# Graph attention layer with edge sorting, online softmax, ELU, residual and normalisation

A Trainium2 kernel in raw Bass, and a series of changes to it. Each change is traced through the code, then its result is given.

The vector engine counts edges per block of 128 receivers into `totals`, the tensor engine turns these counts into offsets, and the vector engine ranks every edge into `place` in four column segments. The scalar engine stages each segment's addresses and words, GPSIMD scatters them to DRAM, and the sorted list is loaded back into `words`. Then 452 chunks of 512 edges run in a pipeline: GPSIMD gathers sender rows, the tensor engine forms hidden values and sums, and the vector and scalar engines keep a running maximum and exponentials per block. ELU, the residual and the normalisation finish the output. Every order between engines, and most of the order within the vector engine, comes from counted semaphores; the assertions fix `T` at 1,612 and `NB` at 49.

## The inputs

The reference program's inputs, by name, type and shape:

~~~text
x: float32 [6250, 128]
src: int32 [206250]
dst: int32 [206250]
edge_attr_128: float32 [206250, 128]
L0_gnn_W_lin: float32 [128, 128]
L0_gnn_b_lin: float32 [128]
L0_gnn_W_att: float32 [256, 128]
L0_gnn_b_att: float32 [128]
L0_gnn_w_alpha: float32 [128, 1]
~~~

## The kernel

This version passes the check below.

~~~python
from contextlib import ExitStack
import concourse.bass as bass
from concourse import mybir
F32 = mybir.dt.float32
BF16 = mybir.dt.bfloat16
I32 = mybir.dt.int32
U16 = mybir.dt.uint16
ALU = mybir.AluOpType
ACT = mybir.ActivationFunctionType
AX_X = mybir.AxisListType.X
P = 128
BIG = float(2.0 ** 100)
PAD = 255
CAP = 60.0
EPS = 1e-5
SLOPE = 0.2
def gnn_kernel(nc, x, src, dst, w_lin, b_lin, w_att, b_att, w_alpha, out):
    N, F = x.shape
    E = src.shape[0]
    NB = -(-N // P)
    TAIL = N - (NB - 1) * P
    T = -(-E // P)
    FULL = E // T
    REST = E - FULL * T
    C = 4
    CHUNK = C * P
    NCH = (P * T) // CHUNK + NB
    AHEAD = 2
    U = 6
    W = (NCH + U) * C
    R = 2 * F + 1
    HALF = 13
    PAIRS = T // (2 * HALF)
    assert F == P and PAIRS * 2 * HALF == T and NCH == 452
    SEGS = [4, 10, 24, 24]
    assert sum(SEGS) == PAIRS
    seg_cols = [2 * HALF * n for n in SEGS]
    seg_from = [sum(seg_cols[:i]) for i in range(len(SEGS))]
    SEGMAX = max(seg_cols)
    table = nc.dram_tensor("qv_table", [NB * P, 2 * F], F32, kind="Internal").ap()
    sorted_list = nc.dram_tensor("sorted_list", [P * W, 1], I32, kind="Internal").ap()
    blocks_dram = nc.dram_tensor("chunk_blocks", [1, 4 * P], I32, kind="Internal").ap()
    with ExitStack() as ctx:
        def sb(name, shape, dt):
            return ctx.enter_context(nc.sbuf_tensor(name, shape, dt))
        def psum(name, shape, dt):
            return ctx.enter_context(nc.psum_tensor(name, shape, dt))
        def sem(name):
            return ctx.enter_context(nc.semaphore(name))
        identf = sb("identf", [P, P], F32)
        identb = sb("identb", [P, P], BF16)
        big_ident = sb("big_ident", [P, P], BF16)
        before = sb("before", [P, P], F32)
        onesf = sb("onesf", [P, P], F32)
        lane_i = sb("lane_i", [P, P], I32)
        lane = sb("lane", [P, P], BF16)
        bucket_i = sb("bucket_i", [P, NB], I32)
        bucket = sb("bucket", [P, NB], F32)
        pick = sb("pick", [2 * C, C, P], BF16)
        ones_row = sb("ones_row", [1, CHUNK], BF16)
        neg_big = sb("neg_big", [1, P], BF16)
        x_sb = sb("x_sb", [P, NB, F], F32)
        w3 = sb("w3", [P, 3 * F], F32)
        bias3 = sb("bias3", [1, 3 * F], F32)
        w_row = sb("w_row", [P, F], F32)
        x_turn = sb("x_turn", [P, 2, F], F32)
        xT = sb("xT", [P, 2, P], F32)
        qv_out = sb("qv_out", [P, 2, 2 * F], F32)
        parts_mem = sb("parts_mem", [P, NB * 3 * F], BF16)
        sums = sb("sums", [P, NB, F + 1], F32)
        peak = sb("peak", [P, NB], F32)
        recv = sb("recv", [P, T], I32)
        send = sb("send", [P, T], I32)
        word = sb("word", [P, T], I32)
        block_of = sb("block_of", [P, T], BF16)
        place = sb("place", [P, T], F32)
        addr = sb("addr", [P, T], I32)
        match = sb("match", [P, SEGMAX], BF16)
        count = sb("count", [P, SEGMAX], F32)
        totals = sb("totals", [P, NB], F32)
        run = sb("run", [P, NB], F32)
        nb_f = sb("nb_f", [P, NB], F32)
        nb_i = sb("nb_i", [P, NB], I32)
        ends = sb("ends", [P, NB], F32)
        chunk_i = sb("chunk_i", [P, 4], I32)
        chunk_no = sb("chunk_no", [P, 4], F32)
        passed = sb("passed", [P, 4, NB], F32)
        blk_f = sb("blk_f", [P, 4], F32)
        blk_i = sb("blk_i", [P, 4], I32)
        staged = sb("staged", [P, 2, 2, HALF], I32)
        words = sb("words", [P, W], I32)
        senders = sb("senders", [P, W], I32)
        lanes = sb("lanes", [P, W], BF16)
        blocks = sb("blocks", [1, 4 * P], I32)
        index = sb("index", [P, U, C], I32)
        rows = sb("rows", [P, U, C, R], F32)
        onehot = sb("onehot", [P, U, C, P], BF16)
        onehotT = sb("onehotT", [P, 3, CHUNK], BF16)
        leaky = sb("leaky", [P, CHUNK], F32)
        sloped = sb("sloped", [P, 2, CHUNK], F32)
        waste = sb("waste", [P, C, F], F32)
        logit = sb("logit", [P, 2, C], F32)
        logit_parts = sb("logit_parts", [P, 2, 2 * C], BF16)
        logitT = sb("logitT", [2 * C, 2, P], BF16)
        chunk_max = sb("chunk_max", [P, 1], F32)
        new_max = sb("new_max", [P, 1], F32)
        peak_hi = sb("peak_hi", [P, 3], BF16)
        peak_lo = sb("peak_lo", [P, 3], BF16)
        rounded = sb("rounded", [P, 1], F32)
        growth = sb("growth", [P, 2], F32)
        shrink = sb("shrink", [P, 2], F32)
        below = sb("below", [P, C], F32)
        capped = sb("capped", [P, 2, C], F32)
        weight = sb("weight", [P, 2, C], F32)
        weighted = sb("weighted", [P, 2, C, P], F32)
        recip = sb("recip", [P, NB], F32)
        stats = sb("stats", [P, NB, 6], F32)
        moments = sb("moments", [P, NB, 2], F32)
        onehotT_ps = psum("onehotT_ps", [P, 2, 2 * CHUNK], BF16)
        hidden_ps = psum("hidden_ps", [P, 2, CHUNK], F32)
        masked_ps = psum("masked_ps", [P, CHUNK], F32)
        sums_ps = psum("sums_ps", [P, CHUNK], F32)
        logitT_ps = psum("logitT_ps", [2 * C, 2 * CHUNK], BF16)
        peak_ps = psum("peak_ps", [P, 4, P], F32)
        turn_ps = (masked_ps, sums_ps)
        p_parts = parts_mem[:].rearrange("p (b s f) -> p b s f", s=3, f=F)
        elu_work = parts_mem[:].bitcast(F32)[:, 0:NB * F].rearrange("p (b f) -> p b f", f=F)
        p_f32 = sums[:, :, 0:F]
        filled = sem("filled")
        consts = sem("consts")
        consts_v = sem("consts_v")
        edges_in = sem("edges_in")
        x_in = sem("x_in")
        weights_in = sem("weights_in")
        prepared = sem("prepared")
        counted = sem("counted")
        totals_ps = sem("totals_ps")
        based = sem("based")
        ranked = sem("ranked")
        addressed = sem("addressed")
        seg_ready = sem("seg_ready")
        padded = sem("padded")
        scatter_staged = sem("scatter_staged")
        scattered = [sem("scattered0"), sem("scattered1")]
        blk_ready = sem("blk_ready")
        blk_stored = sem("blk_stored")
        blk_loaded = sem("blk_loaded")
        x_staged = sem("x_staged")
        xT_ps = sem("xT_ps")
        xT_ready = sem("xT_ready")
        pqv_ps = sem("pqv_ps")
        p_ready = sem("p_ready")
        qv_ready = sem("qv_ready")
        qv_stored = [sem("qv_stored0"), sem("qv_stored1")]
        words_in = sem("words_in")
        unpacked = sem("unpacked")
        split = sem("split")
        indexed = sem("indexed")
        gathered = [sem(f"gathered{r}") for r in range(U)]
        onehot_ready = sem("onehot_ready")
        onehotT_done = sem("onehotT_done")
        onehotT_ready = sem("onehotT_ready")
        hidden_done = sem("hidden_done")
        sloped_ready = sem("sloped_ready")
        leaky_ready = sem("leaky_ready")
        logit_ready = sem("logit_ready")
        logit_hi_ready = sem("logit_hi_ready")
        logit_lo_ready = sem("logit_lo_ready")
        logitT_done = sem("logitT_done")
        logitT_ready = sem("logitT_ready")
        masked_done = sem("masked_done")
        chunk_max_ready = sem("chunk_max_ready")
        new_max_ready = sem("new_max_ready")
        peak_hi_ready = sem("peak_hi_ready")
        peak_lo_ready = sem("peak_lo_ready")
        rounded_ready = sem("rounded_ready")
        growth_ready = sem("growth_ready")
        peak_ready = sem("peak_ready")
        edge_peak_done = sem("edge_peak_done")
        below_ready = sem("below_ready")
        capped_ready = sem("capped_ready")
        weight_ready = sem("weight_ready")
        shrink_ready = sem("shrink_ready")
        weighted_ready = sem("weighted_ready")
        chunk_sums_done = sem("chunk_sums_done")
        sums_ready = sem("sums_ready")
        finish = sem("finish")
        exp_done = sem("exp_done")
        sqrt_done = sem("sqrt_done")
        normed = sem("normed")
        stored = sem("stored")
        BODIES = NCH // U
        PAIRS_X = NB // 2
        assert NB % 2 == 1
        def chunks(eng, step):
            for j in range(U):
                step(0, j)
            with eng.Fori(1, BODIES) as i:
                for j in range(U):
                    step(i, j)
            for j in range(NCH - BODIES * U):
                step(BODIES, j)
        def past(k, n):
            return not isinstance(k, int) or k >= n
        block = ctx.enter_context(nc.Block())
        @block.sync
        def _(sp):
            sp.wait_ge(filled, 4)
            for t, a in ((recv, src), (send, dst)):
                sp.dma_start(t[0:FULL, :], a[0:FULL * T].rearrange("(p c) -> p c", c=T)).then_inc(edges_in, 16)
                sp.dma_start(t[FULL:FULL + 1, 0:REST],
                             a[FULL * T:E].rearrange("(p c) -> p c", p=1)).then_inc(edges_in, 16)
            sp.dma_start(w3[:, 0:F], w_att[0:F, :]).then_inc(weights_in, 16)
            sp.dma_start(w3[:, F:2 * F], w_att[F:2 * F, :]).then_inc(weights_in, 16)
            sp.dma_start(w3[:, 2 * F:3 * F], w_lin).then_inc(weights_in, 16)
            sp.dma_start(bias3[0:1, 0:F], b_att.rearrange("(a d) -> a d", a=1)).then_inc(weights_in, 16)
            sp.dma_start(bias3[0:1, 2 * F:3 * F], b_lin.rearrange("(a d) -> a d", a=1)).then_inc(weights_in, 16)
            sp.dma_start(w_row[:], w_alpha.rearrange("d a -> a d").to_broadcast([P, F])).then_inc(weights_in, 16)
            sp.dma_start(x_sb[:, 0:NB - 1, :],
                         x[0:(NB - 1) * P, :].rearrange("(b p) f -> p b f", p=P)).then_inc(x_in, 16)
            sp.dma_start(x_sb[0:TAIL, NB - 1, :], x[(NB - 1) * P:N, :]).then_inc(x_in, 16)
            sp.wait_ge(filled, 5)
            sp.dma_start(sorted_list.rearrange("(p w) a -> p (w a)", w=W), words[:]).then_inc(padded, 16)
            def store_rows(b, j):
                sp.wait_ge(qv_ready, b + 1)
                sp.dma_start(table[bass.ds(b * P, P), :], qv_out[:, j, :]).then_inc(qv_stored[j], 16)
            with sp.Fori(0, PAIRS_X) as i:
                for j in (0, 1):
                    store_rows(i * 2 + j, j)
            store_rows(NB - 1, 0)
            sp.wait_ge(blk_ready, 1)
            sp.dma_start(blocks_dram.rearrange("a (p g) -> (a p) g", g=4), blk_i[:]).then_inc(blk_stored, 16)
            sp.wait_ge(blk_stored, 16)
            sp.dma_start(blocks[:], blocks_dram).then_inc(blk_loaded, 16)
            sp.wait_ge(scattered[0], 16 * HALF * PAIRS)
            sp.wait_ge(scattered[1], 16 * HALF * PAIRS)
            sp.dma_start(words[:], sorted_list.rearrange("(p w) a -> p (w a)", w=W)).then_inc(words_in, 16)
            sp.wait_ge(normed, NB)
            sp.dma_start(out[0:(NB - 1) * P, :].rearrange("(b p) f -> p b f", p=P),
                         x_sb[:, 0:NB - 1, :]).then_inc(stored, 16)
            sp.dma_start(out[(NB - 1) * P:N, :], x_sb[0:TAIL, NB - 1, :]).then_inc(stored, 16)
            sp.wait_ge(qv_stored[0], 16 * (PAIRS_X + 1))
            sp.wait_ge(qv_stored[1], 16 * PAIRS_X)
            sp.wait_ge(stored, 32)
        @block.gpsimd
        def _(pool):
            g = nc.gpsimd
            g.iota(lane_i[:], pattern=[[1, P]], base=0, channel_multiplier=0).then_inc(consts, 1)
            g.iota(bucket_i[:], pattern=[[1, NB]], base=0, channel_multiplier=0).then_inc(consts, 1)
            g.iota(chunk_i[:], pattern=[[1, 4]], base=0, channel_multiplier=4).then_inc(consts, 1)
            pool.wait_ge(filled, 10)
            for t, one in ((identf, 1.0), (identb, 1.0), (big_ident, BIG)):
                g.affine_select(out=t[:], in_=t[:], compare_op=ALU.not_equal, fill=one, base=0,
                                pattern=[[-1, P]], channel_multiplier=1).then_inc(consts, 1)
            g.affine_select(out=before[:], in_=before[:], compare_op=ALU.is_gt, fill=0.0, base=0,
                            pattern=[[1, P]], channel_multiplier=-1).then_inc(consts, 1)
            g.affine_select(out=pick[:], in_=pick[:], compare_op=ALU.not_equal, fill=1.0, base=0,
                            pattern=[[-1, C], [0, P]], channel_multiplier=1).then_inc(consts, 1)
            pool.wait_ge(consts, 8)
            g.affine_select(out=pick[:], in_=pick[:], compare_op=ALU.not_equal, fill=1.0, base=-C,
                            pattern=[[-1, C], [0, P]], channel_multiplier=1).then_inc(consts, 1)
            pool.wait_ge(padded, 16)
            with pool.Fori(0, PAIRS) as i:
                for h in (0, 1):
                    pool.wait_ge(scatter_staged, i * 2 + h + 1)
                    for c in range(HALF):
                        g.indirect_dma_start(
                            out=sorted_list, in_=staged[:, h, 1, c:c + 1], in_offset=None,
                            out_offset=bass.IndirectOffsetOnAxis(ap=staged[:, h, 0, c:c + 1], axis=0),
                        ).then_inc(scattered[h], 16)
            pool.wait_ge(qv_stored[0], 16 * (PAIRS_X + 1))
            pool.wait_ge(qv_stored[1], 16 * PAIRS_X)
            def gather(i, j):
                k = i * U + j
                pool.wait_ge(indexed, k + 1)
                if past(k, U):
                    pool.wait_ge(chunk_sums_done, k - U + 1)
                for c in range(C):
                    g.indirect_dma_start(
                        out=rows[:, j, c, 0:2 * F], out_offset=None, in_=table,
                        in_offset=bass.IndirectOffsetOnAxis(ap=index[:, j, c:c + 1], axis=0),
                    ).then_inc(gathered[j], 16)
            chunks(pool, gather)
            for k in range(NCH, NCH + AHEAD):
                gather(k // U, k % U)
        @block.scalar
        def _(act):
            a = nc.scalar
            act.wait_ge(x_in, 32)
            def stage_x(b, j):
                if past(b, 2):
                    act.wait_ge(xT_ps, b - 1)
                a.activation(x_turn[:, j, :], x_sb[:, bass.ds(b, 1), :].rearrange("p a f -> p (a f)"),
                             ACT.Copy).then_inc(x_staged, 1)
            def copy_xT(b, j):
                act.wait_ge(xT_ps, b + 1)
                a.activation(xT[:, j, :], turn_ps[j][:, 0:P], ACT.Copy).then_inc(xT_ready, 1)
            def copy_pqv(i, j):
                b = i * 2 + j
                act.wait_ge(pqv_ps, b + 1)
                a.activation(p_f32[:, bass.ds(b, 1), :].rearrange("p a f -> p (a f)"),
                             hidden_ps[:, j, 0:F], ACT.Copy).then_inc(p_ready, 1)
                if past(b, 2):
                    act.wait_ge(qv_stored[j], i * 16)
                a.activation(qv_out[:, j, :], hidden_ps[:, j, F:3 * F], ACT.Copy).then_inc(qv_ready, 1)
            def copy_pair(i):
                for j in (0, 1):
                    stage_x(i * 2 + j, j)
                for j in (0, 1):
                    copy_xT(i * 2 + j, j)
                for j in (0, 1):
                    copy_pqv(i, j)
            copy_pair(0)
            with act.Fori(1, PAIRS_X) as i:
                copy_pair(i)
            stage_x(NB - 1, 0)
            copy_xT(NB - 1, 0)
            copy_pqv(PAIRS_X, 0)
            def stage(i, h):
                if past(i, 1):
                    act.wait_ge(scattered[h], i * (16 * HALF))
                at = (i * 2 + h) * HALF
                a.activation(staged[:, h, 0, :], addr[:, bass.ds(at, HALF)], ACT.Copy)
                a.activation(staged[:, h, 1, :], word[:, bass.ds(at, HALF)], ACT.Copy).then_inc(scatter_staged, 1)
            done = 0
            for s, n in enumerate(SEGS):
                act.wait_ge(seg_ready, s + 1)
                if s == 0:
                    for h in (0, 1):
                        stage(0, h)
                with act.Fori(max(done, 1), done + n) as i:
                    for h in (0, 1):
                        stage(i, h)
                done += n
            def stage_index(k, r, rounds):
                if past(k, U):
                    act.wait_ge(gathered[r], rounds * (16 * C))
                a.activation(index[:, r, :], senders[:, bass.ds(k * C, C)], ACT.Copy).then_inc(indexed, 1)
            def copy_onehotT(k, j):
                act.wait_ge(onehotT_done, k + 1)
                if past(k, 3):
                    act.wait_ge(edge_peak_done, k - 2)
                a.activation(onehotT[:, j % 3, :], onehotT_ps[:, j % 2, 0:CHUNK], ACT.Copy).then_inc(onehotT_ready, 1)
            def slope(k, j):
                act.wait_ge(hidden_done, k + 1)
                if past(k, 2):
                    act.wait_ge(leaky_ready, k - 1)
                a.activation(sloped[:, j % 2, :], hidden_ps[:, j % 2, :], ACT.Copy, scale=SLOPE).then_inc(sloped_ready, 1)
            def copy_logitT(k, j):
                act.wait_ge(logitT_done, k + 1)
                if past(k, 2):
                    act.wait_ge(masked_done, k - 1)
                a.activation(logitT[:, j % 2, :], logitT_ps[:, 0:P], ACT.Copy).then_inc(logitT_ready, 1)
            def exponentials(k, j):
                act.wait_ge(growth_ready, k + 1)
                if past(k, 2):
                    act.wait_ge(sums_ready, k - 1)
                a.activation(shrink[:, j % 2:j % 2 + 1], growth[:, j % 2:j % 2 + 1], ACT.Exp).then_inc(shrink_ready, 1)
                act.wait_ge(capped_ready, k + 1)
                if past(k, 2):
                    act.wait_ge(weighted_ready, k - 1)
                a.activation(weight[:, j % 2, :], capped[:, j % 2, :], ACT.Exp).then_inc(weight_ready, 1)
            act.wait_ge(unpacked, 3)
            for k in range(U - 1):
                stage_index(k, k, 0)
            copy_onehotT(0, 0)
            copy_onehotT(1, 1)
            slope(0, 0)
            slope(1, 1)
            copy_logitT(0, 0)
            def step(i, j):
                k = i * U + j
                exponentials(k, j)
                copy_onehotT(k + 2, j + 2)
                slope(k + 2, j + 2)
                copy_logitT(k + 1, j + 1)
                stage_index(k + U - 1, (j + U - 1) % U, i + (j >= 1))
            chunks(act, step)
            act.wait_ge(finish, 4)
            a.activation(elu_work, elu_work, ACT.Exp).then_inc(exp_done, 1)
            act.wait_ge(finish, 9)
            a.activation(recip[:], recip[:], ACT.Sqrt).then_inc(sqrt_done, 1)
        @block.tensor
        def _(pe):
            t = nc.tensor
            pe.wait_ge(consts, 9)
            pe.wait_ge(filled, 15)
            pe.wait_ge(counted, NB)
            t.matmul(peak_ps[:, 0, 0:NB], before[:], totals[:], start=True, stop=True)
            t.matmul(peak_ps[:, 1, 0:NB], onesf[:], totals[:], start=True, stop=True).then_inc(totals_ps, 1)
            pe.wait_ge(weights_in, 6 * 16)
            def turn_x(b, j):
                if past(b, 2):
                    pe.wait_ge(xT_ready, b - 1)
                pe.wait_ge(x_staged, b + 1)
                t.transpose(turn_ps[j][:, 0:P], x_turn[:, j, :], identf[:]).then_inc(xT_ps, 1)
            def project(b, j):
                pe.wait_ge(xT_ready, b + 1)
                if past(b, 2):
                    pe.wait_ge(qv_ready, b - 1)
                t.matmul(hidden_ps[:, j, 0:3 * F], xT[:, j, :], w3[:], start=True, stop=False)
                t.matmul(hidden_ps[:, j, 0:3 * F], onesf[0:1, :], bias3[:], start=False, stop=True).then_inc(pqv_ps, 1)
            def pair(i):
                for j in (0, 1):
                    turn_x(i * 2 + j, j)
                for j in (0, 1):
                    project(i * 2 + j, j)
            pair(0)
            with pe.Fori(1, PAIRS_X) as i:
                pair(i)
            turn_x(NB - 1, 0)
            project(NB - 1, 0)
            def turn_onehot(k, j):
                pe.wait_ge(onehot_ready, k + 1)
                if past(k, 2):
                    pe.wait_ge(onehotT_ready, k - 1)
                for c in range(C):
                    mm = t.transpose(onehotT_ps[:, j % 2, c * P:(c + 1) * P], onehot[:, j % U, c, :], identb[:])
                mm.then_inc(onehotT_done, 1)
            def turn_logit(k, j):
                pe.wait_ge(logit_lo_ready, k + 1)
                if past(k, 1):
                    pe.wait_ge(logitT_ready, k)
                t.transpose(logitT_ps[:, 0:P], logit_parts[:, j % 2, :], identb[:]).then_inc(logitT_done, 1)
            def hidden(k, j, rounds):
                b = pe.value_load(blocks[0:1, bass.ds(k, 1)], min_val=0, max_val=NB - 1)
                pe.wait_ge(onehotT_ready, k + 1)
                pe.wait_ge(gathered[j % U], rounds * (16 * C))
                if past(k, 2):
                    pe.wait_ge(leaky_ready, k - 1)
                for c in range(C):
                    here = hidden_ps[:, j % 2, c * P:(c + 1) * P]
                    for s in range(3):
                        t.matmul(here, onehotT[:, j % 3, c * P:(c + 1) * P],
                                 p_parts[:, bass.ds(b, 1), s, :].rearrange("p a f -> p (a f)"),
                                 start=(s == 0), stop=False)
                    mm = t.matmul(here, identf[:], rows[:, j % U, c, 0:F], start=False, stop=True)
                mm.then_inc(hidden_done, 1)
            def mask(k, j):
                pe.wait_ge(logitT_ready, k + 1)
                if past(k, 1):
                    pe.wait_ge(chunk_max_ready, k)
                whole = masked_ps[:]
                t.matmul(whole, neg_big[:], ones_row[:], start=True, stop=False, skip_group_check=True)
                t.matmul(whole, big_ident[:], onehotT[:, j % 3, :], start=False, stop=False, skip_group_check=True)
                for c in range(C):
                    mm = t.matmul(whole[:, c * P:(c + 1) * P], pick[:, c, :], logitT[:, j % 2, :],
                                  start=False, stop=(c == C - 1), skip_group_check=True)
                mm.then_inc(masked_done, 1)
            def edge_peak(k, j):
                pe.wait_ge(peak_lo_ready, k + 1)
                if past(k, 1):
                    pe.wait_ge(below_ready, k)
                for c in range(C):
                    here = peak_ps[:, 0, c:c + 1]
                    lhs = onehotT[:, j % 3, c * P:(c + 1) * P]
                    t.matmul(here, lhs, peak_hi[:, j % 3:j % 3 + 1], start=True, stop=False)
                    mm = t.matmul(here, lhs, peak_lo[:, j % 3:j % 3 + 1], start=False, stop=True)
                mm.then_inc(edge_peak_done, 1)
            def chunk_sums(k, j):
                pe.wait_ge(weighted_ready, k + 1)
                if past(k, 1):
                    pe.wait_ge(sums_ready, k)
                for c in range(C):
                    mm = t.matmul(sums_ps[:, 0:F + 1], weighted[:, j % 2, c, :], rows[:, j % U, c, F:R],
                                  start=(c == 0), stop=(c == C - 1))
                mm.then_inc(chunk_sums_done, 1)
            pe.wait_ge(blk_loaded, 16)
            pe.wait_ge(split, 6)
            for k in (0, 1):
                turn_onehot(k, k)
            for k in (0, 1):
                hidden(k, k, 1)
            turn_logit(0, 0)
            mask(0, 0)
            edge_peak(0, 0)
            def step(i, j):
                k = i * U + j
                turn_onehot(k + 2, j + 2)
                turn_logit(k + 1, j + 1)
                hidden(k + 2, j + 2, i + 1 + (j + 2) // U)
                mask(k + 1, j + 1)
                chunk_sums(k, j)
                edge_peak(k + 1, j + 1)
            chunks(pe, step)
        @block.vector
        def _(dve):
            v = nc.vector
            v.memset(recv[:, REST:], NB * P - 1).then_inc(filled, 1)
            v.memset(send[:, REST:], 0).then_inc(filled, 1)
            v.memset(x_sb[:, NB - 1, :], 0.0).then_inc(filled, 1)
            v.memset(bias3[:], 0.0).then_inc(filled, 1)
            v.memset(words[:], PAD).then_inc(filled, 1)
            v.memset(identf[:], 0.0).then_inc(filled, 1)
            v.memset(identb[:], 0.0).then_inc(filled, 1)
            v.memset(big_ident[:], 0.0).then_inc(filled, 1)
            v.memset(before[:], 1.0).then_inc(filled, 1)
            v.memset(pick[:], 0.0).then_inc(filled, 1)
            v.memset(onesf[:], 1.0).then_inc(filled, 1)
            v.memset(ones_row[:], 1.0).then_inc(filled, 1)
            v.memset(neg_big[:], -BIG).then_inc(filled, 1)
            v.memset(peak[:], -BIG).then_inc(filled, 1)
            v.memset(rows[:, :, :, 2 * F:R], 1.0).then_inc(filled, 1)
            dve.wait_ge(consts, 3)
            v.tensor_copy(lane[:], lane_i[:]).then_inc(consts_v, 1)
            v.tensor_copy(bucket[:], bucket_i[:]).then_inc(consts_v, 1)
            v.tensor_copy(chunk_no[:], chunk_i[:]).then_inc(consts_v, 1)
            dve.wait_ge(edges_in, 64)
            v.tensor_scalar(addr[:], recv[:], 7, None, ALU.arith_shift_right).then_inc(prepared, 1)
            dve.wait_ge(prepared, 1)
            v.tensor_scalar(recv[:], recv[:], P - 1, None, ALU.bitwise_and).then_inc(prepared, 1)
            v.tensor_copy(block_of[:], addr[:]).then_inc(prepared, 1)
            dve.wait_ge(prepared, 3)
            v.scalar_tensor_tensor(out=word[:], in0=send[:], scalar=256.0, in1=recv[:],
                                   op0=ALU.mult, op1=ALU.add).then_inc(prepared, 1)
            dve.wait_ge(consts_v, 3)
            with dve.Fori(0, NB) as b:
                dve.wait_ge(counted, b)
                v.tensor_scalar(place[:], block_of[:], bucket[:, bass.ds(b, 1)], None, ALU.is_equal,
                                ALU.add, accum_out=totals[:, bass.ds(b, 1)]).then_inc(counted, 1)
            dve.wait_ge(totals_ps, 1)
            v.tensor_scalar(nb_i[:], peak_ps[:, 1, 0:NB], float(CHUNK - 1), None, ALU.add).then_inc(based, 1)
            dve.wait_ge(based, 1)
            v.tensor_scalar(nb_i[:], nb_i[:], CHUNK.bit_length() - 1, None, ALU.arith_shift_right).then_inc(based, 1)
            dve.wait_ge(based, 2)
            v.tensor_copy(nb_f[:], nb_i[:]).then_inc(based, 1)
            dve.wait_ge(based, 3)
            v.tensor_tensor_scan(ends[:], nb_f[:], nb_f[:], 0.0, ALU.add, ALU.max).then_inc(based, 1)
            dve.wait_ge(based, 4)
            v.tensor_tensor(run[:], ends[:], nb_f[:], ALU.subtract).then_inc(based, 1)
            dve.wait_ge(based, 5)
            v.scalar_tensor_tensor(out=run[:], in0=run[:], scalar=float(CHUNK), in1=peak_ps[:, 0, 0:NB],
                                   op0=ALU.mult, op1=ALU.add).then_inc(based, 1)
            v.tensor_tensor(passed[:], ends[:].unsqueeze(1).to_broadcast([P, 4, NB]),
                            chunk_no[:].unsqueeze(2).to_broadcast([P, 4, NB]), ALU.is_le).then_inc(based, 1)
            dve.wait_ge(based, 7)
            v.tensor_reduce(blk_f[:], passed[:], AX_X, ALU.add).then_inc(based, 1)
            dve.wait_ge(based, 8)
            v.tensor_scalar(blk_i[:], blk_f[:], float(NB - 1), None, ALU.min).then_inc(blk_ready, 1)
            for s, (at, n) in enumerate(zip(seg_from, seg_cols)):
                with dve.Fori(0, NB) as b:
                    base = (b + s * NB) * 4
                    dve.wait_ge(ranked, base)
                    v.tensor_scalar(match[:, 0:n], block_of[:, at:at + n], bucket[:, bass.ds(b, 1)], None,
                                    ALU.is_equal).then_inc(ranked, 1)
                    dve.wait_ge(ranked, base + 1)
                    v.tensor_tensor_scan(count[:, 0:n], match[:, 0:n], match[:, 0:n], run[:, bass.ds(b, 1)],
                                         ALU.add, ALU.max).then_inc(ranked, 1)
                    dve.wait_ge(ranked, base + 2)
                    v.copy_predicated(place[:, at:at + n], match[:, 0:n].bitcast(U16), count[:, 0:n]).then_inc(ranked, 1)
                    v.tensor_copy(run[:, bass.ds(b, 1)], count[:, n - 1:n]).then_inc(ranked, 1)
                dve.wait_ge(ranked, (s + 1) * NB * 4)
                cols = slice(at, at + n)
                v.tensor_scalar(recv[:, cols], place[:, cols], -1.0, None, ALU.add).then_inc(addressed, 1)
                dve.wait_ge(addressed, 3 * s + 1)
                v.tensor_scalar(send[:, cols], recv[:, cols], P - 1, None, ALU.bitwise_and).then_inc(addressed, 1)
                dve.wait_ge(addressed, 3 * s + 2)
                v.tensor_scalar(recv[:, cols], recv[:, cols], 7, None, ALU.arith_shift_right).then_inc(addressed, 1)
                dve.wait_ge(addressed, 3 * s + 3)
                v.scalar_tensor_tensor(out=addr[:, cols], in0=send[:, cols], scalar=float(W), in1=recv[:, cols],
                                       op0=ALU.mult, op1=ALU.add).then_inc(seg_ready, 1)
            dve.wait_ge(p_ready, NB)
            for s in range(3):
                v.tensor_copy(p_parts[:, :, s, :], p_f32).then_inc(split, 1)
                dve.wait_ge(split, 2 * s + 1)
                if s < 2:
                    v.tensor_tensor(p_f32, p_f32, p_parts[:, :, s, :], ALU.subtract).then_inc(split, 1)
                    dve.wait_ge(split, 2 * s + 2)
            v.memset(sums[:], 0.0).then_inc(split, 1)
            dve.wait_ge(words_in, 16)
            v.tensor_scalar(senders[:], words[:], 8, None, ALU.arith_shift_right).then_inc(unpacked, 1)
            dve.wait_ge(unpacked, 1)
            v.tensor_scalar(words[:], words[:], 255, None, ALU.bitwise_and).then_inc(unpacked, 1)
            dve.wait_ge(unpacked, 2)
            v.tensor_copy(lanes[:], words[:]).then_inc(unpacked, 1)
            dve.wait_ge(unpacked, 3)
            dve.wait_ge(weights_in, 6 * 16)
            dve.wait_ge(blk_loaded, 16)
            def make_onehot(k, j):
                v.tensor_tensor(onehot[:, j % U], lane[:].unsqueeze(1).to_broadcast([P, C, P]),
                                lanes[:, bass.ds(k * C, C)].unsqueeze(2).to_broadcast([P, C, P]),
                                ALU.is_equal).then_inc(onehot_ready, 1)
            def logits(k, j):
                if past(k, 1):
                    dve.wait_ge(logit_ready, k)
                dve.wait_ge(sloped_ready, k + 1)
                v.tensor_tensor(leaky[:], hidden_ps[:, j % 2, :], sloped[:, j % 2, :], ALU.max).then_inc(leaky_ready, 1)
                dve.wait_ge(leaky_ready, k + 1)
                for c in range(C):
                    dot = v.tensor_tensor_reduce(waste[:, c, :], leaky[:, c * P:(c + 1) * P], w_row[:], 1.0, 0.0,
                                                 ALU.mult, ALU.add, logit[:, j % 2, c:c + 1])
                dot.then_inc(logit_ready, 1)
            def split_logits(k, j):
                dve.wait_ge(logit_ready, k + 1)
                if past(k, 2):
                    dve.wait_ge(logitT_done, k - 1)
                parts = logit_parts[:, j % 2, :]
                v.tensor_copy(parts[:, 0:C], logit[:, j % 2, :]).then_inc(logit_hi_ready, 1)
                dve.wait_ge(logit_hi_ready, k + 1)
                v.tensor_tensor(parts[:, C:2 * C], logit[:, j % 2, :], parts[:, 0:C],
                                ALU.subtract).then_inc(logit_lo_ready, 1)
            def raise_peak(k, j, b):
                dve.wait_ge(masked_done, k + 1)
                v.tensor_reduce(chunk_max[:], masked_ps[:], AX_X, ALU.max).then_inc(chunk_max_ready, 1)
                dve.wait_ge(chunk_max_ready, k + 1)
                if past(k, 1):
                    dve.wait_ge(peak_ready, k)
                at = peak[:, bass.ds(b, 1)]
                v.tensor_tensor(new_max[:], chunk_max[:], at, ALU.max).then_inc(new_max_ready, 1)
                hi, lo = peak_hi[:, j % 3:j % 3 + 1], peak_lo[:, j % 3:j % 3 + 1]
                dve.wait_ge(new_max_ready, k + 1)
                v.tensor_copy(hi, new_max[:]).then_inc(peak_hi_ready, 1)
                dve.wait_ge(peak_hi_ready, k + 1)
                v.tensor_tensor(lo, new_max[:], hi, ALU.subtract).then_inc(peak_lo_ready, 1)
                dve.wait_ge(peak_lo_ready, k + 1)
                v.tensor_tensor(rounded[:], hi, lo, ALU.add).then_inc(rounded_ready, 1)
                dve.wait_ge(rounded_ready, k + 1)
                if past(k, 2):
                    dve.wait_ge(shrink_ready, k - 1)
                v.tensor_tensor(growth[:, j % 2:j % 2 + 1], at, rounded[:], ALU.subtract).then_inc(growth_ready, 1)
                dve.wait_ge(growth_ready, k + 1)
                v.tensor_tensor(at, hi, lo, ALU.add).then_inc(peak_ready, 1)
            def exponent(k, j):
                dve.wait_ge(edge_peak_done, k + 1)
                v.tensor_tensor(below[:], logit[:, j % 2, :], peak_ps[:, 0, 0:C], ALU.subtract).then_inc(below_ready, 1)
                dve.wait_ge(below_ready, k + 1)
                if past(k, 2):
                    dve.wait_ge(weight_ready, k - 1)
                v.tensor_scalar(capped[:, j % 2, :], below[:], CAP, None, ALU.min).then_inc(capped_ready, 1)
            def weigh(k, j):
                dve.wait_ge(weight_ready, k + 1)
                if past(k, 2):
                    dve.wait_ge(chunk_sums_done, k - 1)
                v.tensor_tensor(weighted[:, j % 2], onehot[:, j % U],
                                weight[:, j % 2, :].unsqueeze(2).to_broadcast([P, C, P]),
                                ALU.mult).then_inc(weighted_ready, 1)
            def add_sums(k, j, b):
                dve.wait_ge(chunk_sums_done, k + 1)
                dve.wait_ge(shrink_ready, k + 1)
                if past(k, 1):
                    dve.wait_ge(sums_ready, k)
                at = sums[:, bass.ds(b, 1), :].rearrange("p a f -> p (a f)")
                v.scalar_tensor_tensor(out=at, in0=at, scalar=shrink[:, j % 2:j % 2 + 1], in1=sums_ps[:, 0:F + 1],
                                       op0=ALU.mult, op1=ALU.add).then_inc(sums_ready, 1)
            def block_at(k):
                return dve.value_load(blocks[0:1, bass.ds(k, 1)], min_val=0, max_val=NB - 1)
            for k in range(3):
                make_onehot(k, k)
            logits(0, 0)
            split_logits(0, 0)
            raise_peak(0, 0, block_at(0))
            def step(i, j):
                k = i * U + j
                b, following = block_at(k), block_at(k + 1)
                exponent(k, j)
                logits(k + 1, j + 1)
                split_logits(k + 1, j + 1)
                weigh(k, j)
                make_onehot(k + 3, j + 3)
                raise_peak(k + 1, j + 1, following)
                add_sums(k, j, b)
            chunks(dve, step)
            dve.wait_ge(sums_ready, NCH)
            v.tensor_scalar(recip[:], sums[:, :, F], 1e-12, None, ALU.max).then_inc(finish, 1)
            dve.wait_ge(finish, 1)
            v.reciprocal(recip[:], recip[:]).then_inc(finish, 1)
            dve.wait_ge(finish, 2)
            n = sums[:, :, 0:F]
            v.tensor_tensor(n, n, recip[:].unsqueeze(2).to_broadcast([P, NB, F]), ALU.mult).then_inc(finish, 1)
            dve.wait_ge(finish, 3)
            v.tensor_scalar(elu_work, n, 0.0, None, ALU.min).then_inc(finish, 1)
            v.scalar_tensor_tensor(out=x_sb[:], in0=n, scalar=0.0, in1=x_sb[:], op0=ALU.max, op1=ALU.add).then_inc(finish, 1)
            dve.wait_ge(finish, 5)
            dve.wait_ge(exp_done, 1)
            v.scalar_tensor_tensor(out=x_sb[:], in0=elu_work, scalar=-1.0, in1=x_sb[:], op0=ALU.add, op1=ALU.add).then_inc(finish, 1)
            dve.wait_ge(finish, 6)
            for b in range(NB):
                last = v.bn_stats(stats[:, b, :], x_sb[:, b, :])
            last.then_inc(finish, 1)
            dve.wait_ge(finish, 7)
            for b in range(NB):
                last = v.bn_aggr(moments[:, b, :], stats[:, b, :])
            last.then_inc(finish, 1)
            dve.wait_ge(finish, 8)
            v.tensor_scalar(recip[:], moments[:, :, 1], EPS, None, ALU.add).then_inc(finish, 1)
            dve.wait_ge(sqrt_done, 1)
            v.reciprocal(recip[:], recip[:]).then_inc(finish, 1)
            dve.wait_ge(finish, 10)
            for b in range(NB):
                v.tensor_scalar(x_sb[:, b, :], x_sb[:, b, :], moments[:, b, 0:1], recip[:, b:b + 1],
                                ALU.subtract, ALU.mult).then_inc(normed, 1)
_INS = ["x", "src", "dst", "L0_gnn_W_lin", "L0_gnn_b_lin", "L0_gnn_W_att", "L0_gnn_b_att", "L0_gnn_w_alpha"]
def kernel(**inputs):
    import numpy as _np
    import concourse.bacc as _bacc
    from concourse import mybir as _mybir
    from concourse.bass_utils import run_bass_kernel_spmd as _run
    nc = _bacc.Bacc("TRN2", target_bir_lowering=False, num_devices=1)
    arrays, args = {}, []
    for name in _INS:
        a = _np.ascontiguousarray(inputs[name])
        arrays[f"in_{name}"] = a
        args.append(nc.dram_tensor(f"in_{name}", a.shape, _mybir.dt.from_np(a.dtype), kind="ExternalInput").ap())
    shape = inputs["x"].shape
    args.append(nc.dram_tensor("out_0", shape, F32, kind="ExternalOutput").ap())
    gnn_kernel(nc, *args)
    r = _run(nc, [arrays], core_ids=[0])
    return r.results[0]["out_0"]
~~~

## The check

Each version is built for the chip and then run in the instruction-level simulator with its race detector on. The run must end, and the outputs must be finite and agree with the reference within bounds. A version can fail by a data race (a PSUM bank conflict among them), a semaphore race, a deadlock, NaN or inf, wrong values, a read of memory that it has not written, or a refusal by the build. The simulator fills memory that was never written with NaN and refuses most reads of bytes that still belong to an earlier tile.

## Change 1, to the kernel above

~~~diff
--- before.py
+++ after.py
@@ -385,7 +385,7 @@
             t = nc.tensor
             pe.wait_ge(consts, 9)
             pe.wait_ge(filled, 15)
-            pe.wait_ge(counted, NB)
+            pe.wait_ge(counted, NB + 1)
             t.matmul(peak_ps[:, 0, 0:NB], before[:], totals[:], start=True, stop=True)
             t.matmul(peak_ps[:, 1, 0:NB], onesf[:], totals[:], start=True, stop=True).then_inc(totals_ps, 1)
             pe.wait_ge(weights_in, 6 * 16)
@@ -537,9 +537,11 @@
             v.tensor_reduce(blk_f[:], passed[:], AX_X, ALU.add).then_inc(based, 1)
             dve.wait_ge(based, 8)
             v.tensor_scalar(blk_i[:], blk_f[:], float(NB - 1), None, ALU.min).then_inc(blk_ready, 1)
+            dve.wait_ge(blk_ready, 1)
+            v.memset(place[:], 0.0).then_inc(ranked, 1)
             for s, (at, n) in enumerate(zip(seg_from, seg_cols)):
                 with dve.Fori(0, NB) as b:
-                    base = (b + s * NB) * 4
+                    base = (b + s * NB) * 4 + 1
                     dve.wait_ge(ranked, base)
                     v.tensor_scalar(match[:, 0:n], block_of[:, at:at + n], bucket[:, bass.ds(b, 1)], None,
                                     ALU.is_equal).then_inc(ranked, 1)
~~~

The change raises the tensor engine's wait on `counted` to `NB + 1`, zeroes `place` before the ranking loops with an increment of `ranked`, and shifts `base` by one. Two things are to be checked: whether the wait on `ranked` after each segment covers the last `copy_predicated` into `place`, and whether the increments of `counted` add up to `NB + 1`.

`ranked` gets one increment from the new fill and four from each of 49 passes, so segment 0 ends at 197. In its last pass `base` is 193, and `copy_predicated` starts at `base + 2`, 195; it and the copy into `run` supply 196 and 197. The Trainium skill, "PSUM — Partial Sum Buffer", says that the VectorE queue is strict FIFO and that an increment attached to an engine instruction fires on its completion. `dve.wait_ge(ranked, (s + 1) * NB * 4)`, 196, therefore covers `copy_predicated`; only the copy into `run` is left, and it does not touch `place`.

`counted` is incremented by one line, the counting `tensor_scalar`, which runs 49 times. `pe.wait_ge(counted, NB + 1)` asks for 50.

After pass 48 the vector engine stops at `dve.wait_ge(totals_ps, 1)`. `totals_ps` is incremented only by the second matmul, which stands behind the wait for 50. The tensor engine lacks one `counted` at 49, the vector engine lacks one `totals_ps` at 0, and each needs the other to move. The kernel deadlocks before the ranking loops.

Verdict: it deadlocks.

Result: the version deadlocked.

~~~text
DeadlockException: Deadlock detected!
simulate(): machine quiescent with 29 timeline(s) still parked — deadlock:
  core 0 I-1036: parked on DeviceAcquire { device: Engine { engine: PE, component: WAIT_STAGE }, role: OTHER, parts: DeviceParts { mask: 65535, mode: 0 } }
  core 0 I-1036: parked on SemWait { wait: SyncWait { sync_type: semaphore, id: 107, ant_name: Some("counted"), wait_mode: sem_ge_imm, wait_value: Some(50), wait_reg: None }, receive_overhead_ns: 29 }
  core 0 I-1037: parked on DeviceAcquire { device: Engine { engine: PE, component: WAIT_STAGE }, role: OTHER, parts: DeviceParts { mask: 65535, mode: 0 } }
  core 0 I-1039: parked on DeviceAcquire { device: Engine { engine: PE, component: WAIT_STAGE }, role: OTHER, parts: DeviceParts { mask: 65535, mode: 0 } }
[cut]
~~~

## Change 2, to the kernel above

~~~diff
--- before.py
+++ after.py
@@ -385,7 +385,7 @@
             t = nc.tensor
             pe.wait_ge(consts, 9)
             pe.wait_ge(filled, 15)
-            pe.wait_ge(counted, NB)
+            pe.wait_ge(counted, NB + 1)
             t.matmul(peak_ps[:, 0, 0:NB], before[:], totals[:], start=True, stop=True)
             t.matmul(peak_ps[:, 1, 0:NB], onesf[:], totals[:], start=True, stop=True).then_inc(totals_ps, 1)
             pe.wait_ge(weights_in, 6 * 16)
@@ -549,7 +549,7 @@
                     dve.wait_ge(ranked, base + 2)
                     v.copy_predicated(place[:, at:at + n], match[:, 0:n].bitcast(U16), count[:, 0:n]).then_inc(ranked, 1)
                     v.tensor_copy(run[:, bass.ds(b, 1)], count[:, n - 1:n]).then_inc(ranked, 1)
-                dve.wait_ge(ranked, (s + 1) * NB * 4)
+                dve.wait_ge(ranked, (s + 1) * NB * 4 + 1)
                 cols = slice(at, at + n)
                 v.tensor_scalar(recv[:, cols], place[:, cols], -1.0, None, ALU.add).then_inc(addressed, 1)
                 dve.wait_ge(addressed, 3 * s + 1)
~~~

The change raises by one the value of `counted` that the tensor engine awaits before its first matmuls, and the value of `ranked` that the vector engine awaits after each segment. Two things are to be checked: whether `counted` receives `NB + 1` increments, and whether `ranked` can reach `(s + 1) * NB * 4 + 1` by the end of segment `s`.

One line increments `counted`: the counting `tensor_scalar` with `.then_inc(counted, 1)`, once per trip of `dve.Fori(0, NB)`, which makes 49 increments. `pe.wait_ge(counted, NB + 1)` asks for 50, and it stands before both matmuls that read `totals`. After its last pass the vector engine reaches `dve.wait_ge(totals_ps, 1)`, and `totals_ps` is incremented only by the second of those matmuls. The tensor engine holds at 49 of 50 and the vector engine at 0 of 1, each waiting for the other. The scalar engine then starves at `act.wait_ge(xT_ps, b + 1)`, since the transposes stand behind the same tensor wait, and GPSIMD starves at `scatter_staged`.

`ranked` starts at 0 and gains four per pass, so segment 0 makes 49 * 4 = 196 increments. The edited wait asks for 197, and the next increment belongs to segment 1, behind that wait on the same engine. This is a second deadlock. It is not the one met, because the vector engine stops at `totals_ps` before any ranking instruction.

Verdict: it deadlocks.

Result: the version deadlocked.

~~~text
DeadlockException: Deadlock detected!
simulate(): machine quiescent with 28 timeline(s) still parked — deadlock:
  core 0 I-1036: parked on DeviceAcquire { device: Engine { engine: PE, component: WAIT_STAGE }, role: OTHER, parts: DeviceParts { mask: 65535, mode: 0 } }
  core 0 I-1036: parked on SemWait { wait: SyncWait { sync_type: semaphore, id: 107, ant_name: Some("counted"), wait_mode: sem_ge_imm, wait_value: Some(50), wait_reg: None }, receive_overhead_ns: 29 }
  core 0 I-1037: parked on DeviceAcquire { device: Engine { engine: PE, component: WAIT_STAGE }, role: OTHER, parts: DeviceParts { mask: 65535, mode: 0 } }
  core 0 I-1039: parked on DeviceAcquire { device: Engine { engine: PE, component: WAIT_STAGE }, role: OTHER, parts: DeviceParts { mask: 65535, mode: 0 } }
[cut]
~~~

## Change 3, to the kernel above

~~~diff
--- before.py
+++ after.py
@@ -385,7 +385,7 @@
             t = nc.tensor
             pe.wait_ge(consts, 9)
             pe.wait_ge(filled, 15)
-            pe.wait_ge(counted, NB)
+            pe.wait_ge(counted, NB + 1)
             t.matmul(peak_ps[:, 0, 0:NB], before[:], totals[:], start=True, stop=True)
             t.matmul(peak_ps[:, 1, 0:NB], onesf[:], totals[:], start=True, stop=True).then_inc(totals_ps, 1)
             pe.wait_ge(weights_in, 6 * 16)
@@ -514,8 +514,10 @@
             v.scalar_tensor_tensor(out=word[:], in0=send[:], scalar=256.0, in1=recv[:],
                                    op0=ALU.mult, op1=ALU.add).then_inc(prepared, 1)
             dve.wait_ge(consts_v, 3)
+            dve.wait_ge(prepared, 4)
+            v.memset(place[:], 0.0).then_inc(counted, 1)
             with dve.Fori(0, NB) as b:
-                dve.wait_ge(counted, b)
+                dve.wait_ge(counted, b + 1)
                 v.tensor_scalar(place[:], block_of[:], bucket[:, bass.ds(b, 1)], None, ALU.is_equal,
                                 ALU.add, accum_out=totals[:, bass.ds(b, 1)]).then_inc(counted, 1)
             dve.wait_ge(totals_ps, 1)
@@ -549,7 +551,7 @@
                     dve.wait_ge(ranked, base + 2)
                     v.copy_predicated(place[:, at:at + n], match[:, 0:n].bitcast(U16), count[:, 0:n]).then_inc(ranked, 1)
                     v.tensor_copy(run[:, bass.ds(b, 1)], count[:, n - 1:n]).then_inc(ranked, 1)
-                dve.wait_ge(ranked, (s + 1) * NB * 4)
+                dve.wait_ge(ranked, (s + 1) * NB * 4 + 1)
                 cols = slice(at, at + n)
                 v.tensor_scalar(recv[:, cols], place[:, cols], -1.0, None, ALU.add).then_inc(addressed, 1)
                 dve.wait_ge(addressed, 3 * s + 1)
~~~

The change zeroes `place` before the counting loop with an increment of `counted`, and raises by one the waits on `counted` and the wait on `ranked` after each segment. Two things are to be checked: whether the tensor engine's wait on `counted` equals the increments made, and whether `ranked` can reach `(s + 1) * NB * 4 + 1` when segment `s` ends.

`counted` receives one increment from the new `v.memset(place[:], 0.0).then_inc(counted, 1)` and one from each of 49 passes, 50 in all. Pass `b` waits for `b + 1`, the fill and `b` passes, so every pass can start. `pe.wait_ge(counted, NB + 1)` asks for 50 and so covers all 49 columns of `totals`. The matmuls run, `totals_ps` reaches 1, and the vector engine goes on to the ranking loops.

`ranked` has no increment ahead of those loops, and `base` is still `(b + s * NB) * 4`, from 0. Each pass adds four: `match`, `count`, `place` and `run`. Segment 0 ends with 49 * 4 = 196. The line `dve.wait_ge(ranked, (s + 1) * NB * 4 + 1)` asks for 197 at `s` = 0.

Only vector instructions increment `ranked`, and the next of them is the first `match` of segment 1, later on the same in-order engine. The vector engine waits for itself. `seg_ready` stays 0, so the scalar engine stages no segment, GPSIMD waits at `scatter_staged`, and the kernel deadlocks.

Verdict: it deadlocks.

Result: the version deadlocked.

~~~text
DeadlockException: Deadlock detected!
simulate(): machine quiescent with 13 timeline(s) still parked — deadlock:
  Core 0: DVE waits for an instruction of its own.
  The program has branches, so an instruction said to be still to come may never run.
  Core 0: DVE is stuck at I-2457 (TensorScalarPtr, kernel.py:556): ranked (Sem110) is 196 and must be >= 197. DVE I-2474 (TensorScalarPtr, kernel.py:546) would add 1, but comes 8 instructions after this wait, on the same engine; 11 more instructions would add to it.
  Core 0: PL is stuck at I-146 (RegisterMove, just before kernel.py:267): scatter_staged (Sem114) is 0 and must be >= 1. ACT I-561 (Activation, kernel.py:324) would add 1, but comes 
~~~

## Change 4, to the kernel above

~~~diff
--- before.py
+++ after.py
@@ -385,7 +385,7 @@
             t = nc.tensor
             pe.wait_ge(consts, 9)
             pe.wait_ge(filled, 15)
-            pe.wait_ge(counted, NB)
+            pe.wait_ge(counted, NB + 1)
             t.matmul(peak_ps[:, 0, 0:NB], before[:], totals[:], start=True, stop=True)
             t.matmul(peak_ps[:, 1, 0:NB], onesf[:], totals[:], start=True, stop=True).then_inc(totals_ps, 1)
             pe.wait_ge(weights_in, 6 * 16)
@@ -514,8 +514,10 @@
             v.scalar_tensor_tensor(out=word[:], in0=send[:], scalar=256.0, in1=recv[:],
                                    op0=ALU.mult, op1=ALU.add).then_inc(prepared, 1)
             dve.wait_ge(consts_v, 3)
+            dve.wait_ge(prepared, 4)
+            v.memset(place[:], 0.0).then_inc(counted, 1)
             with dve.Fori(0, NB) as b:
-                dve.wait_ge(counted, b)
+                dve.wait_ge(counted, b + 1)
                 v.tensor_scalar(place[:], block_of[:], bucket[:, bass.ds(b, 1)], None, ALU.is_equal,
                                 ALU.add, accum_out=totals[:, bass.ds(b, 1)]).then_inc(counted, 1)
             dve.wait_ge(totals_ps, 1)
@@ -537,9 +539,11 @@
             v.tensor_reduce(blk_f[:], passed[:], AX_X, ALU.add).then_inc(based, 1)
             dve.wait_ge(based, 8)
             v.tensor_scalar(blk_i[:], blk_f[:], float(NB - 1), None, ALU.min).then_inc(blk_ready, 1)
+            dve.wait_ge(blk_ready, 1)
+            v.memset(place[:], 0.0).then_inc(ranked, 1)
             for s, (at, n) in enumerate(zip(seg_from, seg_cols)):
                 with dve.Fori(0, NB) as b:
-                    base = (b + s * NB) * 4
+                    base = (b + s * NB) * 4 + 1
                     dve.wait_ge(ranked, base)
                     v.tensor_scalar(match[:, 0:n], block_of[:, at:at + n], bucket[:, bass.ds(b, 1)], None,
                                     ALU.is_equal).then_inc(ranked, 1)
@@ -549,7 +553,7 @@
                     dve.wait_ge(ranked, base + 2)
                     v.copy_predicated(place[:, at:at + n], match[:, 0:n].bitcast(U16), count[:, 0:n]).then_inc(ranked, 1)
                     v.tensor_copy(run[:, bass.ds(b, 1)], count[:, n - 1:n]).then_inc(ranked, 1)
-                dve.wait_ge(ranked, (s + 1) * NB * 4)
+                dve.wait_ge(ranked, (s + 1) * NB * 4 + 1)
                 cols = slice(at, at + n)
                 v.tensor_scalar(recv[:, cols], place[:, cols], -1.0, None, ALU.add).then_inc(addressed, 1)
                 dve.wait_ge(addressed, 3 * s + 1)
~~~

The change zeroes `place` before the counting loop and again before the ranking loops, counting the fills on `counted` and `ranked`, and raises waits on both semaphores by one. Two things are to be checked: whether every wait on `counted` matches the increments made by then, and whether `base` and the wait after each segment match those of `ranked`.

`prepared` gets four increments, from `addr`, `recv`, `block_of` and `word`, so the new wait for 4 is met. The first fill of `place` raises `counted` to 1. Pass `b` waits for `b + 1`, the fill and `b` earlier passes, so writes of `place` stay in order and pass 0 is not blocked. The 49 passes end at 50, and `pe.wait_ge(counted, NB + 1)` needs 50: every column of `totals` is written before the matmuls read them.

The second fill waits for `blk_ready`, which depends through `based` on `totals_ps`, and that on all 50 increments of `counted`. No counting pass can still be writing `place`. This fill raises `ranked` to 1, and the first `base` is 1, so ranking starts after it. Later starts are at 4 * (b + 49 * s) + 1: the fill plus four per earlier pass.

Segment `s` ends with 196 * (s + 1) + 1 increments, exactly what `dve.wait_ge(ranked, (s + 1) * NB * 4 + 1)` asks for. All writes of `place` are complete before `recv` is computed from it, and no wait exceeds its supply.

Verdict: it passes the check.

Result: the version passed the check.

## Change 5, on top of change 4

~~~diff
--- before.py
+++ after.py
@@ -553,12 +553,11 @@
                     dve.wait_ge(ranked, base + 2)
                     v.copy_predicated(place[:, at:at + n], match[:, 0:n].bitcast(U16), count[:, 0:n]).then_inc(ranked, 1)
                     v.tensor_copy(run[:, bass.ds(b, 1)], count[:, n - 1:n]).then_inc(ranked, 1)
-                dve.wait_ge(ranked, (s + 1) * NB * 4 + 1)
+                dve.wait_ge(ranked, (s + 1) * NB * 4)
                 cols = slice(at, at + n)
                 v.tensor_scalar(recv[:, cols], place[:, cols], -1.0, None, ALU.add).then_inc(addressed, 1)
                 dve.wait_ge(addressed, 3 * s + 1)
                 v.tensor_scalar(send[:, cols], recv[:, cols], P - 1, None, ALU.bitwise_and).then_inc(addressed, 1)
-                dve.wait_ge(addressed, 3 * s + 2)
                 v.tensor_scalar(recv[:, cols], recv[:, cols], 7, None, ALU.arith_shift_right).then_inc(addressed, 1)
                 dve.wait_ge(addressed, 3 * s + 3)
                 v.scalar_tensor_tensor(out=addr[:, cols], in0=send[:, cols], scalar=float(W), in1=recv[:, cols],
@@ -573,7 +572,6 @@
             v.memset(sums[:], 0.0).then_inc(split, 1)
             dve.wait_ge(words_in, 16)
             v.tensor_scalar(senders[:], words[:], 8, None, ALU.arith_shift_right).then_inc(unpacked, 1)
-            dve.wait_ge(unpacked, 1)
             v.tensor_scalar(words[:], words[:], 255, None, ALU.bitwise_and).then_inc(unpacked, 1)
             dve.wait_ge(unpacked, 2)
             v.tensor_copy(lanes[:], words[:]).then_inc(unpacked, 1)
~~~

The change lowers the wait on `ranked` after each segment by one and removes the waits before the in-place shift of `recv` and the in-place mask of `words`. Two things are to be checked: whether the lowered wait covers the last `copy_predicated` into `place`, and whether those in-place writes stay ordered after the instructions that read `recv` into `send` and `words` into `senders`.

In the version it starts from, `ranked` holds 1 from the fill before segment 0. The segment's last pass has `base` 193, and its `copy_predicated` waits for 195; it and the copy into `run` bring 196 and 197. The lowered wait asks for 196. The Trainium skill, "VectorE: DVE Perf Modes", describes one pipe in which an operation's last input is consumed before the next issues, and names read-after-write as the case that needs a semaphore. In that order `copy_predicated` completes first, so 196 covers it. The copy into `run` is awaited at 197, the `base` of segment 1.

The two removed waits stood between a reader and a later in-place writer on that same engine: `send` reads `recv` before the shift, and `senders` reads `words` before the mask. These are write-after-read pairs in which the later instruction itself reads the same columns that it overwrites in place, and they likely pass.

The true dependences keep their waits. `3 * s + 1` precedes both readers of the new `recv`, `3 * s + 3` needs all three `addressed` increments before `addr`, and `dve.wait_ge(unpacked, 2)` needs the mask before `lanes`. Counts are unchanged, so each is reached.

Verdict: it passes the check.

Result: the version passed the check.

## Change 6, to the kernel above

~~~diff
--- before.py
+++ after.py
@@ -537,9 +537,11 @@
             v.tensor_reduce(blk_f[:], passed[:], AX_X, ALU.add).then_inc(based, 1)
             dve.wait_ge(based, 8)
             v.tensor_scalar(blk_i[:], blk_f[:], float(NB - 1), None, ALU.min).then_inc(blk_ready, 1)
+            dve.wait_ge(blk_ready, 1)
+            v.memset(place[:], 0.0).then_inc(ranked, 1)
             for s, (at, n) in enumerate(zip(seg_from, seg_cols)):
                 with dve.Fori(0, NB) as b:
-                    base = (b + s * NB) * 4
+                    base = (b + s * NB) * 4 + 1
                     dve.wait_ge(ranked, base)
                     v.tensor_scalar(match[:, 0:n], block_of[:, at:at + n], bucket[:, bass.ds(b, 1)], None,
                                     ALU.is_equal).then_inc(ranked, 1)
~~~

The change makes the vector engine wait for `blk_ready`, zero `place` with an increment of `ranked`, and start `base` one higher in the ranking loops. Two things are to be checked: whether the fill of `place` is ordered between the last counting pass and the first `copy_predicated`, and whether the wait for `ranked` to reach `(s + 1) * NB * 4` covers the segment's last write of `place`.

`blk_ready` is incremented by the write of `blk_i`, which follows the `based` chain and so `dve.wait_ge(totals_ps, 1)`. `totals_ps` comes from a matmul behind `pe.wait_ge(counted, NB)`, and here the 49 counting passes are the only increments of `counted`. All of them have finished writing `place` before the fill starts. The fill raises `ranked` from 0 to 1, the first `base` is 1, and the first `copy_predicated` waits for 3, so it comes after the fill.

Segment `s` ends with 196 * (s + 1) + 1 increments, one more than `dve.wait_ge(ranked, (s + 1) * NB * 4)` needs. At `s` = 0 the last `copy_predicated` starts at 195, and only it and the copy into `run` remain. The Trainium skill, "PSUM — Partial Sum Buffer", calls the VectorE queue strict FIFO and has engine-attached increments fire on completion, so 196 marks `copy_predicated` done.

What may still be open is the copy into `run`, which `recv` does not read; segment 1 starts at `base` 197 and so waits for it. Each edge's block matches one bucket, so every filled column is overwritten.

Verdict: it passes the check.

Result: the version passed the check.
